# A change to a kernel

A Trainium2 kernel in Tile. Each change is traced through the code before it is run; then its result is given, and at the end why.

## The inputs

From the reference program:

~~~python
kernel_name = 'mk_decoder_postln_d1_seqx_r4_0f63d9'
~~~

The reference program's inputs, by name, type and shape:

~~~text
x: float32 [4, 512, 512]
ctx_1024: float32 [4, 512, 256]
L0_attn_Wq: float32 [512, 512]
L0_attn_Wk: float32 [512, 512]
L0_attn_Wv: float32 [512, 512]
L0_attn_Wo: float32 [512, 512]
L0_attn_rms_w: float32 [512]
L0_xattn_in_proj_w: float32 [512, 256]
L0_xattn_conv_w: float32 [512, 1, 4]
L0_xattn_conv_b: float32 [512]
L0_xattn_x_proj_w: float32 [48, 512]
L0_xattn_dt_proj_w: float32 [512, 16]
L0_xattn_dt_proj_b: float32 [512]
L0_xattn_A_log: float32 [512, 16]
L0_xattn_D: float32 [512]
L0_ffn_router_weight: float32 [64, 512]
L0_ffn_gate_up_proj: float32 [64, 512, 384]
L0_ffn_down_proj: float32 [64, 192, 512]
~~~

## The kernel

This version passes the check below. Parts that the changes do not touch are left out, as marked.

~~~python
from contextlib import ExitStack
import concourse.bass as bass
import concourse.tile as tile
from concourse import mybir
from concourse.bass import IndirectOffsetOnAxis
from concourse._compat import with_exitstack
F32 = mybir.dt.float32
F32R = mybir.dt.float32r
BF16 = mybir.dt.bfloat16
I32 = mybir.dt.int32
AF = mybir.ActivationFunctionType
ALU = mybir.AluOpType
PSUM = bass.MemoryType.PSUM
DRAM = bass.MemoryType.DRAM
B, T, E = 4, 512, 512
H, D = 16, 32
P = 128
NT = T // P
NK = E // P
DM = 256
NS = 16
NE = 64
CAP = 256
NTOK = B * T
FI = 192
ROWS = NTOK + CAP
XW = E + NE
NSLOT = NE * CAP
BIG = 32768.0
L1P = (0.5709343914455971, -0.437830540460525, 0.8083043568124023)
LEAD = 36
YA = (46,) + (36,) * 7
YP = (25, 25)
HOPA, HOPB = 18, 15
SLOTS = 2 * B * NS
RATE_F = (2.6, 3.4)
FS = (2, 5)
RING = 4
CTXB = 1
SCAT = 1
@with_exitstack
def kernel_body(ctx: ExitStack, tc: tile.TileContext, i: dict, out: bass.AP):
    nc = tc.nc
    def pool(name, bufs=1, space=None, stack=ctx):
        if space is None:
            return stack.enter_context(tc.tile_pool(name=name, bufs=bufs))
        return stack.enter_context(tc.tile_pool(name=name, bufs=bufs, space=space))
    dram = pool("dram", 1, DRAM)
    cp = pool("const")
    xext = dram.tile([ROWS, XW], F32, name="xext")
    ya = dram.tile([ROWS, E], F32, name="ya")
    slot_ids = dram.tile([NSLOT, 1], I32, name="slot_ids")
    ident = cp.tile([P, P], F32, name="ident")
    nc.sync.dma_start(ident, i["c_ident"])
    ph1 = ExitStack()
    slot_writes = mixer_body(tc, nc, i, pool, ph1, cp, ident, xext, ya, slot_ids)
    ph1.close()
    ffn_body(tc, nc, i, pool, ctx, cp, ident, xext, ya, slot_ids, out, slot_writes)
def rsqrt_steps(nc, pl, dst, var, eps, tag, n=1.0):
    w = dst.shape[-1]
    v = pl.tile([P, 2, w], F32, tag=tag + "v", name=tag + "v", bufs=2)
    y, q = v[:, 0, :], v[:, 1, :]
    nc.scalar.activation(y, var, AF.Ln, bias=eps, scale=1.0 / n)
    nc.scalar.activation(y, y, AF.Exp, scale=-0.5)
    yield
    nc.vector.scalar_tensor_tensor(q, var, n * 1e-5, y, ALU.add, ALU.mult)
    nc.vector.scalar_tensor_tensor(q, q, -0.5 / n, y, ALU.mult, ALU.mult)
    nc.vector.scalar_tensor_tensor(dst, q, 1.5, y, ALU.add, ALU.mult)
def drain(g, n=10**9):
    for _ in range(n):
        if next(g, "end") == "end":
            return
def after(tc, a, b, sync=True):
    kind = mybir.DependencyClass.Sync if sync else mybir.DependencyClass.NoSync
    tc.add_manual_dep(a.ins, b.ins.name, mybir.DependencyInfo(kind, mybir.DependencyReason.DATA), reason="order")
def unordered(tc, writes, x):
    for w in writes[1:]:
        tc.declare_no_dep(x.ins, w.ins, reason="rows differ")
    after(tc, x, writes[0])
    writes.append(x)
def silu(tc, nc, *args):
    xs = [nc.scalar.activation(dst, src, AF.Silu) for dst, src in args]
    y = nc.scalar.preload_act_table_set("natural_log_exp_and_others")
    return xs, y
HL = T // 2
SEG = HL + 1
def mixer_body(tc, nc, i, pool, st, cp, ident, xext, ya, slot_ids):
    w1 = pool("w1", 1, stack=st)
    sb = pool("sb1", 1, stack=st)
    ps = pool("ps1", 1, PSUM, stack=st)
    dram = pool("dram1", 1, DRAM, stack=st)
    xdram = dram.tile([B, NS, T], F32, name="xdram")
    def mm(name):
        return ps.tile([P, 512], F32, tag="mm", name=name, bufs=2)
    def ma(name):
        return ps.tile([P, 512], F32, tag="ma", name=name, bufs=1)
    turnn = [0]
    def mp(name, first=False):
        turnn[0] += 1
        if first and turnn[0] % 3:
            return ps.tile([P, 512], F32, tag="st", name=name, bufs=2)
        return ps.tile([P, 512], F32, tag="mp", name=name, bufs=1)
    ctxs = {}
    def load_ctx(b):
        for h in range(2):
            c = sb.tile([P, NT, P], F32, tag="ctx", name="ctx", bufs=CTXB)
            nc.sync.dma_start(c, i["ctx_1024"][b, :, h * P : (h + 1) * P].rearrange("(t p) e -> p t e", p=P))
            ctxs[b, h] = c
    def mf(name):
        return ps.tile([P, 512], F32, tag="mf", name=name, bufs=1)
    def wtile(name, shape, src, eng=None):
        t = w1.tile(shape, F32, name=name)
        (eng or nc.sync).dma_start(t, src)
        return t
    def wsplit(name, src):
        hi = w1.tile([P, NK, E], F32R, name=name + "h")
        lo = w1.tile([P, NK, E], F32R, name=name + "l")
        for k in range(0, NK, 2):
            raw = sb.tile([P, NK, SEG], F32, tag="db", name="raw", bufs=RING)
            raw = raw.rearrange("p k l -> p (k l)")[:, 0 : 2 * E].rearrange("p (k e) -> p k e", k=2)
            nc.sync.dma_start(raw, src[:, k : k + 2, :])
            nc.scalar.copy(hi[:, k : k + 2, :], raw)
            nc.gpsimd.tensor_tensor(lo[:, k : k + 2, :], raw, hi[:, k : k + 2, :].bitcast(F32), ALU.subtract)
        return hi, lo
    eps = w1.tile([P, 1], F32, name="eps")
    nc.vector.memset(eps, 1e-5)
    l1pb = w1.tile([P, 1], F32, name="l1pb")
    nc.vector.memset(l1pb, L1P[1])
    l1pt = w1.tile([P, 1], F32, name="l1pt")
    nc.vector.memset(l1pt, 200.0)
    ones1 = w1.tile([P, 1], F32, name="ones1")
    nc.vector.memset(ones1, 1.0)
    winT = w1.tile([P, 2, E], F32, name="winT")
    xpT = w1.tile([P, NK, 48], F32, name="xpT")
    rtT = w1.tile([P, NK, NE], F32, name="rtT")
    dtwS = w1.tile([80, E], F32R, name="dtwS")
    dtS = w1.tile([80, T], F32R, name="dtS")
    nc.gpsimd.memset(dtwS.bitcast(F32), 0.0)
    nc.gpsimd.memset(dtS.bitcast(F32), 0.0)
    def layernorm(dst, src, tmp, ssum, tag):
        ssq = sb.tile([P, 1], F32, tag=tag + "q", name="ssq", bufs=2)
        nc.scalar.activation(tmp, src, AF.Square, bias=ssum, scale=-float(E), accum_out=ssq)
        rs = sb.tile([P, 2], F32, tag=tag + "r", name="lnr", bufs=2)
        yield from rsqrt_steps(nc, sb, rs[:, 0:1], ssq, eps, tag, float(E) ** 3)
        nc.vector.tensor_scalar(rs[:, 1:2], ssum, -1.0 / E, rs[:, 0:1], ALU.mult, ALU.mult)
        yield
        nc.scalar.activation(dst, src, AF.Identity, bias=rs[:, 1:2], scale=rs[:, 0:1])
    def load_x(b, t):
        xt = sb.tile([P, E], F32, tag="xt", name="xt", bufs=3)
        nc.sync.dma_start(xt, i["x"][b, t * P : (t + 1) * P, :])
        xts[b, t] = xt
# ... lines 152 to 155 left out
    def attn_a(b, t):
# ... lines 157 to 161 left out
        xh = sb.tile([P, E], F32R, tag="xh", name="xh", bufs=1)
        nc.scalar.copy(xh, pt)
        yield
        xl = sb.tile([P, E], F32R, tag="xl", name="xl", bufs=1)
        nc.vector.tensor_tensor(xl, pt, xh.bitcast(F32), ALU.subtract)
        yield
        def proj(dst, w):
            n = 0
            for xj, wj in ((xh, w[0]), (xh, w[1]), (xl, w[0])):
                for k in range(NK):
                    nc.tensor.matmul(dst, xj[:, k * P : (k + 1) * P], wj[:, k, :], start=(n == 0), stop=(n == 3 * NK - 1))
                    n += 1
                    if n == 6:
                        yield
            yield
        rot = []
        for name, w in (("q", wq), ("k", wk)):
            pq = ma("p" + name)
            yield from proj(pq, w)
            r = sb.tile([P, H, 2, 16], F32, tag=name + "r", name=name + "r", bufs=1 + (name == "k"))
# ... lines 182 to 184 left out
            m2 = sb.tile([P, H, 2, 8], F32, tag="m2", name="m2", bufs=1)
# ... lines 186 to 194 left out
        v = sb.tile([P, E], F32, tag="v", name="v", bufs=1)
# ... lines 196 to 202 left out
        qT = sb.tile([P, E], F32, tag="qT", name="qT", bufs=1)
        nc.scalar.copy(qT, pt)
        qTd = None
        if t > 0:
            qTd = sb.tile([P, E], F32, tag="qTd", name="qTd", bufs=1)
# ... lines 208 to 213 left out
        kT = sb.tile([P, E], F32, tag="kT", name="kT", bufs=1)
# ... lines 215 to 220 left out
    def attn_b(b, t):
        kv = kvs.get(b)
        qT, qTd, kT, kd, v = qkvs.pop((b, t))
        pa = ps.tile([P, 512], F32, tag="pa", name="pa", bufs=1)
        def scores(hh):
            hs = slice(hh * 32, hh * 32 + 32)
            sc = mm("sc")
            for g in range(NK):
                gs = slice(g * P, (g + 1) * P)
                nc.tensor.matmul(sc[:, gs], kT[hs, gs], qT[hs, gs], start=True, stop=True, tile_position=(hh * 32, 0))
            return sc
        def decay(hh, sc):
            sm = sb.tile([P, 512], F32, tag="sm", name="sm", bufs=2)
            nc.vector.tensor_tensor(sm, sc, dmT[:, 4 * hh : 4 * hh + 4, :].rearrange("p h c -> p (h c)"), ALU.mult)
            return sm
        def intra(hh, sm):
            hs = slice(hh * 32, hh * 32 + 32)
            for g in range(NK):
                gs = slice(g * P, (g + 1) * P)
                h = 4 * g + hh
                nc.tensor.matmul(pa[hs, gs], v[:, h * 32 : h * 32 + 32], sm[:, gs],
                                 start=(t == 0 and g == 0), stop=True, skip_group_check=True, tile_position=(0, hh * 32))
# ... lines 243 to 262 left out
        sq = sb.tile([P, E], F32, tag="sm", name="sq", bufs=2)
        nc.scalar.activation(sq, pa, AF.Square)
        aT = sb.tile([P, E], F32, tag="aT", name="aT", bufs=1)
        nc.scalar.copy(aT, pa)
        if t < NT - 1:
            bdb = bdm.rearrange("p (o c) -> p o c", o=1).to_broadcast([P, NK, P])
            pk3 = pk.rearrange("p (g c) -> p g c", g=NK)
            if t == 0:
                kv = sb.tile([P, NK, P], F32, tag="kv", name="kv", bufs=1)
                nc.vector.tensor_tensor(kv, pk3, bdb, ALU.mult)
                kvs[b] = kv
            else:
                nkv = sb.tile([P, E], F32, tag="sm", name="nkv", bufs=2).rearrange("p (g c) -> p g c", g=NK)
                nc.vector.tensor_tensor(nkv, pk3, bdb, ALU.mult)
                nc.gpsimd.tensor_tensor(kv, kv, rck.rearrange("p (g o) -> p g o", o=1).to_broadcast([P, NK, P]), ALU.mult)
                nc.gpsimd.tensor_tensor(kv, kv, nkv, ALU.add)
        yield
        pss = mm("pss")
# ... lines 281 to 283 left out
        rstd = sb.tile([P, 1], F32, tag="rstd", name="rstd", bufs=2)
        rg = rsqrt_steps(nc, sb, rstd, pss[:, 0:1], eps, "rs", float(E))
        drain(rg, 1)
        po = mm("po")
        for k in range(NK):
            nc.tensor.matmul(po, aT[:, k * P : (k + 1) * P], wo[:, k, :], start=(k == 0), stop=(k == NK - 1))
            if k == 1:
                yield
        drain(rg)
        yield
        xr = xts.pop((b, t))
        if (b, t) in nextx:
            load_x(*nextx[b, t])
        xsum = sb.tile([P, 1], F32, tag="xsum", name="xsum", bufs=2)
        nc.vector.scalar_tensor_tensor(xr, po, rstd, xr, ALU.mult, ALU.add, accum_out=xsum)
        yield
        x1 = sb.tile([P, E], F32, tag="x1", name="x1", bufs=6)
        yield from layernorm(x1, xr, x1, xsum, "a")
        x1s[b, t] = x1
        yield
    us, cTs = {}, {}
    def prep(b):
        ctxT = sb.tile([P, 2, T], F32, tag="ctxT", name="ctxT", bufs=1)
        if b > 0:
            load_ctx(b)
        for h in range(2):
            c = ctxs.pop((b, h))
            pt = mp("pt_c", b == 0)
            for t in range(NT):
                nc.tensor.transpose(pt[:, t * P : (t + 1) * P], c[:, t, :], ident)
            yield
            nc.scalar.copy(ctxT[:, h, :], pt)
            yield
        u = sb.tile([P, NK, T], F32, tag="u", name="u", bufs=1)
        for k in range(NK):
            px = mp("px", b == 0)
            for h in range(2):
                nc.tensor.matmul(px, winT[:, h, k * P : (k + 1) * P], ctxT[:, h, :], start=(h == 0), stop=(h == 1))
            yield
            cv = u[:, k, :]
            nc.scalar.activation(cv, px, AF.Identity, bias=convb[:, k : k + 1], scale=convw[:, k, 3:4])
            yield
            for s in range(1, 4):
                nc.vector.scalar_tensor_tensor(cv[:, s:], px[:, : T - s], convw[:, k, 3 - s : 4 - s], cv[:, s:], ALU.mult, ALU.add)
            yield
        if b == 0:
            xs, y = silu(tc, nc, *((u[:, k, :], u[:, k, :]) for k in range(NK)))
            for x in xs:
                after(tc, y, x, sync=False)
            after(tc, nc.scalar.activation(aA, aA, AF.Exp), y, sync=False)
            nc.vector.tensor_scalar(aA, aA, -1.0, None, ALU.mult)
        else:
            silu(tc, nc, (u.rearrange("p k l -> p (k l)"), u.rearrange("p k l -> p (k l)")))
        yield
        pxd = mp("pxd", b == 0)
        for k in range(NK):
            nc.tensor.matmul(pxd[0:48, :], xpT[:, k, :], u[:, k, :], start=(k == 0), stop=(k == NK - 1))
        yield
        xd = sb.tile([P, NT, P], F32, tag="ctx", name="xd", bufs=CTXB)[0:48].rearrange("p t e -> p (t e)")
        nc.scalar.copy(xd, pxd[0:48, :])
        nc.scalar.copy(dtS[0:16, :], xd[0:16, :])
        nc.scalar.copy(dtS[64:80, :], xd[0:16, :])
        nc.vector.tensor_tensor(dtS[32:48, :], xd[0:16, :], dtS[0:16, :].bitcast(F32), ALU.subtract)
        nc.sync.dma_start(xdram[b], xd[16:32, :])
        yield
        pct = mp("pct", b == 0)
        for t in range(NT):
            nc.tensor.transpose(pct[:, t * 16 : (t + 1) * 16], xd[32:48, t * P : (t + 1) * P], ident[32:48, 32:48])
        yield
        cT = sb.tile([P, NT, NS], F32, tag="cT", name="cT", bufs=2)
        nc.scalar.copy(cT.rearrange("p t n -> p (t n)"), pct[:, 0 : NT * NS])
        us[b], cTs[b] = u, cT
        yield
    halves = {}
    def prep_half(b, h):
        u = us[b]
        cols = slice(h * HL, (h + 1) * HL)
        dt = sb.tile([P, NK, HL], F32, tag="dt", name="dt", bufs=2)
        dtu = sb.tile([P, NK, HL], F32, tag="dtu", name="dtu", bufs=2)
        for k in range(0, NK, 2):
            pd = mp("pd", (b, h) == (0, 0))
            for kk in (k, k + 1):
                nc.tensor.matmul(pd[:, (kk - k) * HL : (kk - k + 1) * HL], dtwS[:, kk * P : (kk + 1) * P], dtS[:, cols], start=True, stop=True)
            yield
            yield from softplus(dt[:, k : k + 2, :], pd.rearrange("p (k l) -> p k l", k=2), k)
# ... lines 369 to 371 left out
        for t in (2 * h, 2 * h + 1):
            ud = sb.tile([P, 2, HL], F32, tag="e", name="ud", bufs=1).rearrange("p k l -> p (k l)").rearrange("p (k l) -> p k l", k=NK)
# ... lines 374 to 380 left out
            a = sb.tile([P, E], F32, tag="acc", name="acc", bufs=6)
            nc.scalar.copy(a, pu)
            acc.append(a)
            if t % 2:
                halves[b, h] = (dt, dtu, acc)
            yield
    def softplus(dst, src, k):
        ax = sb.tile([P, 2, HL], F32, tag="ax", name="ax", bufs=1)
        e = sb.tile([P, 2, HL], F32, tag="e", name="e", bufs=1)
        pl = sb.tile([P, 2, HL], F32, tag="pl", name="pl", bufs=1)
        mk = sb.tile([P, 2, HL], mybir.dt.uint8, tag="mk", name="mk", bufs=1)
        for j in range(2):
            nc.scalar.activation(dst[:, j, :], src[:, j, :], AF.Relu, bias=dtb[:, k + j : k + j + 1])
            nc.scalar.activation(ax[:, j, :], src[:, j, :], AF.Abs, bias=dtb[:, k + j : k + j + 1])
        yield
        nc.scalar.activation(e, ax, AF.Exp, scale=-1.0)
        nc.scalar.activation(ax, e, AF.Ln, bias=1.0)
        nc.scalar.activation(pl, e, AF.Square, scale=L1P[0], bias=l1pb)
        nc.scalar.activation(mk, e, AF.Relu, scale=-1e4, bias=l1pt)
        yield
        nc.vector.scalar_tensor_tensor(pl, pl, L1P[2], e, ALU.add, ALU.mult)
        nc.vector.copy_predicated(ax, mk, pl)
        nc.vector.tensor_tensor(dst, ax, dst, ALU.add)
    load_ctx(0)
    win = sb.tile([P, NK, DM], F32, tag="u", name="win", bufs=1)
    nc.scalar.dma_start(win, i["L0_xattn_in_proj_w"].rearrange("(k p) n -> p k n", p=P))
    convw = wtile("convw", [P, NK, 4], i["L0_xattn_conv_w"].rearrange("(k p) o w -> p k (o w)", p=P), nc.scalar)
    convb = wtile("convb", [P, NK], i["L0_xattn_conv_b"].rearrange("(k p) -> p k", p=P))
    xpw = sb.tile([48, E], F32, tag="qT", name="xpw", bufs=1)
    nc.scalar.dma_start(xpw, i["L0_xattn_x_proj_w"])
    dtw = sb.tile([P, NK, 16], F32, tag="kT", name="dtw", bufs=1)
    nc.sync.dma_start(dtw, i["L0_xattn_dt_proj_w"].rearrange("(k p) n -> p k n", p=P))
    dtb = wtile("dtb", [P, NK], i["L0_xattn_dt_proj_b"].rearrange("(k p) -> p k", p=P), nc.scalar)
    aA = wtile("aA", [P, NK, NS], i["L0_xattn_A_log"].rearrange("(k p) n -> p k n", p=P))
    dD = wtile("dD", [P, NK], i["L0_xattn_D"].rearrange("(k p) -> p k", p=P), nc.scalar)
    for h in range(2):
# ... lines 417 to 433 left out
    wq = wsplit("wq", i["L0_attn_Wq"].rearrange("(k p) n -> p k n", p=P))
    cosT = wtile("cosT", [P, NT, 16], i["c_cos"], nc.scalar)
    sinT = wtile("sinT", [P, NT, 16], i["c_sin"], nc.scalar)
    wk = wsplit("wk", i["L0_attn_Wk"].rearrange("(k p) n -> p k n", p=P))
    wv = wsplit("wv", i["L0_attn_Wv"].rearrange("(k p) n -> p k n", p=P))
# ... lines 439 to 445 left out
    rt = sb.tile([NE, E], F32, tag="aT", name="rt", bufs=1)
    nc.scalar.dma_start(rt, i["L0_ffn_router_weight"])
    drain(prep(0))
    drain(prep_half(0, 0))
    for k in range(NK):
        nc.vector.tensor_scalar(wo[:, k, :], wo[:, k, :], rw[:, k : k + 1], None, ALU.mult)
    pt = mm("pt_rt")
    for k in range(NK):
        nc.tensor.transpose(pt[:, k * NE : (k + 1) * NE], rt[:, k * P : (k + 1) * P], ident[:NE, :NE])
    nc.scalar.copy(rtT.rearrange("p k n -> p (k n)"), pt[:, 0 : NK * NE])
    tri = w1.tile([P, P], BF16, name="tri")
    nc.gpsimd.dma_start(tri, i["c_tri"])
    onesb = w1.tile([P, P], BF16, name="onesb")
    nc.vector.memset(onesb, 1.0)
    ecol = wtile("ecol", [P, NE], i["c_ecol"])
    tokid = w1.tile([P, B * NT], I32, name="tokid")
    nc.gpsimd.iota(tokid, [[P, B * NT]], base=0, channel_multiplier=1)
    cnt = w1.tile([P, NE], BF16, name="cnt")
    nc.vector.memset(cnt, 0.0)
    ids0 = sb.tile([P, 2 * NE], I32, tag="sz", name="ids0", bufs=2)
    nc.gpsimd.iota(ids0, [[0, NE], [P, 2]], base=NTOK, channel_multiplier=1)
    slot_writes = [nc.sync.dma_start(slot_ids[:].rearrange("(p c) o -> p (c o)", p=P), ids0)]
    zero = sb.tile([P, E], F32, tag="sz", name="zero", bufs=2)
    nc.vector.memset(zero, 0.0)
    for r in range(CAP // P):
        rs = slice(NTOK + r * P, NTOK + (r + 1) * P)
        nc.sync.dma_start(xext[rs, 0:E], zero)
        nc.sync.dma_start(xext[rs, E:XW], zero[:, 0:NE])
        nc.sync.dma_start(ya[rs, :], zero)
    das = []
    for j in range(2):
        da = w1.tile([P, NK, SEG], F32, name=f"da{j}")
        nc.gpsimd.memset(da, 0.0)
        das.append(da)
    carry = w1.tile([P, NS, NK], F32, name="carry")
    bbs = {}
    dbs = {}
    def scan_bb(m):
        s, n = divmod(m, NS)
        b, h = divmod(s, 2)
        if n % 2 == 0 and m < SLOTS:
            bb = sb.tile([P, 2, HL], F32, tag="bb", name="bb", bufs=2)
            nc.sync.dma_start(bb, xdram[b, n : n + 2, h * HL : (h + 1) * HL].rearrange("(o n) l -> o n l", o=1).to_broadcast([P, 2, HL]))
            bbs[m // 2] = bb
    def scan_mul(m):
        s, n = divmod(m, NS)
        b, h = divmod(s, 2)
        dt, dtu, _ = halves[b, h]
        db = sb.tile([P, NK, SEG], F32, tag="db", name="db", bufs=RING)
        dbs[m] = db
        if h == 0:
            nc.gpsimd.memset(db[:, :, 0], 0.0)
        else:
            nc.gpsimd.tensor_copy(db[:, :, 0], carry[:, n, :])
        nc.gpsimd.tensor_tensor(db[:, :, 1:SEG], dtu, bbs[m // 2][:, n % 2 : n % 2 + 1, :].to_broadcast([P, NK, HL]), ALU.mult)
    def scan_exp(m, ks):
        s, n = divmod(m, NS)
        dt = halves[divmod(s, 2)][0]
        for k in ks:
            nc.scalar.activation(das[n % 2][:, k, 1:SEG], dt[:, k, :], AF.Exp, scale=aA[:, k, n : n + 1])
    def scan_run(m):
        n, h = m % NS, m // NS % 2
        db = dbs[m]
        flat = db.rearrange("p k l -> p (k l)")
        nc.vector.tensor_tensor_scan(flat, das[n % 2].rearrange("p k l -> p (k l)"), flat, 0.0, ALU.mult, ALU.add)
    psts = {}
    def scan_turn(m, j):
        s = dbs[m]
        if j == 0 and m // NS % 2 == 0:
            nc.gpsimd.tensor_copy(carry[:, m % NS, :], s[:, :, HL])
        pst = ps.tile([P, 512], F32, tag="st", name="pst", bufs=2)
        for k in range(NK):
            nc.tensor.transpose(pst[:, k * P : (k + 1) * P], s[:, k, 1 + j * P : 1 + (j + 1) * P], ident)
        psts[m, j] = pst
        if j == 1:
            del dbs[m]
    def scan_sum(m, j):
        s, n = divmod(m, NS)
        b, h = divmod(s, 2)
        acc = halves[b, h][2]
        nc.vector.scalar_tensor_tensor(acc[j], psts.pop((m, j)), cTs[b][:, 2 * h + j, n : n + 1], acc[j], ALU.mult, ALU.add)
    def finish(b, h):
        acc = halves[b, h][2]
        szs, pzs = [], []
        for t in (2 * h, 2 * h + 1):
            pz = mf("pz")
            for k in range(NK):
                nc.tensor.transpose(pz[:, k * P : (k + 1) * P], x1s[b, k][:, t * P : (t + 1) * P], ident)
            sz = sb.tile([P, E], F32, tag="sz", name="sz", bufs=2)
            szs.append(sz)
            yield
            if t % 2 == 0:
                nc.scalar.copy(sz, pz)
                pz = sz
            pzs.append(pz)
            yield
        silu(tc, nc, *zip(szs, pzs))
        yield
        for t in (2 * h, 2 * h + 1):
            x2, sz = acc[t - 2 * h], szs[t - 2 * h]
            nc.vector.tensor_tensor(x2, x2, sz, ALU.mult)
            xsum = sb.tile([P, 1], F32, tag="xsum2", name="xsum2", bufs=2)
            nc.vector.scalar_tensor_tensor(x2, x2, 1.0, x1s[b, t], ALU.mult, ALU.add, accum_out=xsum)
            yield
            yield from layernorm(x2, x2, sz, xsum, "b")
            yield
            r0 = b * T + t * P
            nc.sync.dma_start(xext[r0 : r0 + P, 0:E], x2)
            nc.sync.dma_start(ya[r0 : r0 + P, :], x2)
            pt = mf("pt_2")
            for k in range(NK):
                nc.tensor.transpose(pt[:, k * P : (k + 1) * P], x2[:, k * P : (k + 1) * P], ident)
            yield
            nc.scalar.copy(sz, pt)
            yield
            plg = mf("plg")
            for k in range(NK):
                nc.tensor.matmul(plg[:, 0:NE], sz[:, k * P : (k + 1) * P], rtT[:, k, :], start=(k == 0), stop=(k == NK - 1))
            yield
            wt = sb.tile([P, NE], F32, tag="wt", name="wt", bufs=2)
            yield from route(b, t, plg, wt)
            nc.sync.dma_start(xext[r0 : r0 + P, E:XW], wt)
            yield
    def route(b, t, plg, wt):
        def s64(name, dt=F32):
            return sb.tile([P, NE], dt, tag="r_" + name, name="r_" + name, bufs=1)
        lg = s64("lg")
        nc.vector.tensor_copy(lg, plg[:, 0:NE])
        m8 = sb.tile([P, 8], F32, tag="m8", name="m8", bufs=1)
        nc.vector.max(m8, lg)
        nm = sb.tile([P, 1], F32, tag="nm", name="nm", bufs=1)
# ... lines 577 to 583 left out
        se = sb.tile([P, 2], F32, tag="se", name="se", bufs=1)
        nc.scalar.activation(ex, lg, AF.Exp, bias=nm, accum_out=se[:, 0:1])
        pp = plg[:, NE : 2 * NE]
        nc.tensor.matmul(pp, tri, sel, start=True, stop=False)
        nc.tensor.matmul(pp, onesb, cnt, start=False, stop=True)
        yield
        rs = sb.tile([P, 2], F32, tag="rsm", name="rsm", bufs=1)
        nc.vector.reciprocal(rs[:, 0:1], se[:, 0:1])
        nc.vector.scalar_tensor_tensor(ex, ex, rs[:, 0:1], sel, ALU.mult, ALU.mult, accum_out=se[:, 1:2])
        nc.vector.reciprocal(rs[:, 1:2], se[:, 1:2])
        nc.vector.tensor_scalar(wt, ex, rs[:, 1:2], None, ALU.mult)
        yield
        nc.vector.tensor_tensor(cnt, cnt, sel, ALU.add)
        pos = rp
        nc.vector.tensor_copy(pos, pp)
        hi = lg
        nc.vector.tensor_scalar(hi, pos, 128.0, 1.0 - 128.0 * 128.0, ALU.is_ge, ALU.mult)
        ok = s64("ok")
        nc.vector.scalar_tensor_tensor(ok, pos, float(CAP), sel, ALU.is_lt, ALU.mult)
        nc.vector.scalar_tensor_tensor(hi, pos, 128.0, hi, ALU.mult, ALU.add)
        nc.vector.tensor_tensor(hi, ecol, hi, ALU.subtract)
        nc.vector.tensor_tensor(hi, hi, ok, ALU.mult)
        v8 = sb.tile([P, 8], F32, tag="v8", name="v8", bufs=1)
        nc.vector.max(v8, hi)
        rows = sb.tile([P, 8], I32, tag="rows", name="rows", bufs=3)
        nc.vector.tensor_scalar(rows, v8, -1.0, BIG, ALU.mult, ALU.add)
        scats.extend((rows, b * NT + t, k) for k in range(8))
    scats = []
    def scatter(n):
        for rows, j, k in scats[:n]:
            w = nc.gpsimd.indirect_dma_start(
                out=slot_ids[:], out_offset=IndirectOffsetOnAxis(ap=rows[:, k : k + 1], axis=0),
                in_=tokid[:, j : j + 1], in_offset=None, bounds_check=NSLOT - 1, oob_is_err=False)
            unordered(tc, slot_writes, w)
        del scats[:n]
    tiles = [(b, t) for b in range(B) for t in range(NT)]
    nextx.update(zip(tiles, tiles[2:]))
    def attn_all():
        yield from attn_a(*tiles[0])
        for j, bt in enumerate(tiles):
            gb = attn_b(*bt)
            ga = attn_a(*tiles[j + 1]) if j + 1 < len(tiles) else iter(())
            nb = 0
            for n in range(HOPA):
                drain(ga, 1)
                while nb < (n + 1) * HOPB / HOPA:
                    drain(gb, 1)
                    nb += 1
                yield
            drain(ga)
            drain(gb)
    def prep_all():
        for b in range(B):
            if b > 0:
                yield from prep(b)
                yield from prep_half(b, 0)
            yield from prep_half(b, 1)
    at = attn_all()
    pr = prep_all()
    fin = iter(())
    drain(at, LEAD)
    cn = [0, 0]
    with tc.manual_schedule():
        scan_bb(0)
        scan_mul(0)
        scan_exp(0, range(NK))
        for m in range(SLOTS + 1):
            s, n = divmod(m, NS)
            h = s % 2
            nf = 0
            if n == FS[h] and 0 < s:
                drain(fin)
                fin = finish(*divmod(s - 1, 2))
                nfin = 0
            def others(frac):
                if m == SLOTS:
                    return
                x = (n + frac) / NS
                while cn[0] < sum(YA[:s]) + YA[s] * x:
                    drain(at, 1)
                    cn[0] += 1
                while cn[1] < sum(YP[i % 2] for i in range(s)) + YP[h] * x:
                    drain(pr, 1)
                    cn[1] += 1
            if m % 2 == 0:
                scan_bb(m + 2)
            if m < SLOTS:
                scan_run(m)
            if m > 0:
                scan_turn(m - 1, 0)
                scan_turn(m - 1, 1)
            if m + 1 < SLOTS:
                scan_mul(m + 1)
                scatter(SCAT)
                scan_exp(m + 1, (0, 1))
            others(0.33)
            if m > 0:
                scan_sum(m - 1, 0)
            others(0.5)
            if m > 0:
                scan_sum(m - 1, 1)
            if s > 0 and n >= FS[h]:
                while nfin < RATE_F[h] * (n - FS[h] + 1):
                    drain(fin, 1)
                    nfin += 1
            if m + 1 < SLOTS:
                scan_exp(m + 1, (2, 3))
            others(1.0)
        drain(at)
        drain(fin)
        drain(finish(B - 1, 1))
        scatter(len(scats))
    return slot_writes
def ffn_body(tc, nc, i, pool, st, cp, ident, xext, ya, slot_ids, out, slot_writes):
    sb = pool("sb2", 1, stack=st)
    ps = pool("ps2", 1, PSUM, stack=st)
    ids = sb.tile([P, 2 * NE], I32, name="ids")
    ld = nc.sync.dma_start(ids, slot_ids[:].rearrange("(p c) o -> p (c o)", p=P))
    for w in slot_writes:
        after(tc, ld, w)
    gup = i["L0_ffn_gate_up_proj"]
    dwn = i["L0_ffn_down_proj"]
    NC2 = CAP // P
    raw, wts, rows, xts, pss, hs, outs, adds = {}, {}, {}, {}, {}, {}, {}, {}
    def load(e):
        wg = sb.tile([P, NK, 2 * FI], F32, tag="wg", name="wg", bufs=3)
        nc.sync.dma_start(wg, gup[e].rearrange("(k p) f -> p k f", p=P))
        wd = sb.tile([P, 2, E], F32, tag="wd", name="wd", bufs=3)
        nc.sync.dma_start(wd[:, 0, :], dwn[e, 0:P, :])
        nc.sync.dma_start(wd[0:64, 1, :], dwn[e, P:FI, :])
        raw[e] = (wg, wd)
    def gather(e, c):
        x = sb.tile([P, XW], F32, tag="xg", name="xg", bufs=8)
        nc.gpsimd.indirect_dma_start(
            out=x[:], out_offset=None, in_=xext[:],
            in_offset=IndirectOffsetOnAxis(ap=ids[:, 2 * e + c : 2 * e + c + 1], axis=0))
        rows[e, c] = x
    def wsplit(e, part):
        wg, wd = raw[e]
        if part == 0:
            gh = sb.tile([P, NK, 3, P], F32R, tag="gh", name="gh", bufs=2)
            gl = sb.tile([P, NK, 3, P], F32R, tag="gl", name="gl", bufs=2)
            dh = sb.tile([P, 2, E], F32R, tag="dh", name="dh", bufs=3)
            dl = sb.tile([P, 2, E], F32R, tag="dl", name="dl", bufs=3)
# ... lines 728 to 747 left out
    def turn(e):
        pt = []
        for k in range(NK):
            if k % 2 == 0:
                pt.append(ps.tile([P, 2, CAP], F32, tag="pt", name="pt", bufs=2))
            for c in range(NC2):
                nc.tensor.transpose(pt[-1][:, k % 2, c * P : (c + 1) * P], rows[e, c][:, k * P : (k + 1) * P], ident)
        xts[e] = pt
    def xsplit(e):
        pt = xts[e]
        xh = sb.tile([P, NK, CAP], F32R, tag="xh", name="xh", bufs=2)
        xl = sb.tile([P, NK, CAP], F32R, tag="xl", name="xl", bufs=2)
        for k in range(0, NK, 2):
            nc.scalar.copy(xh[:, k : k + 2, :], pt[k // 2])
            nc.vector.tensor_tensor(xl[:, k : k + 2, :], pt[k // 2], xh[:, k : k + 2, :].bitcast(F32), ALU.subtract)
        xts[e] = (xh, xl)
    def up(e, j):
        gh, gl = wts[e][0:2]
        xh, xl = xts[e]
        if j == 0:
            pg = ps.tile([P, 2, CAP], F32, tag="pg", name="pg", bufs=2)
            pm = ps.tile([P, 512], F32, tag="pm", name="pm", bufs=2)
            pss[e] = (pg, pm)
        pg, pm = pss[e]
        dst = (pg[:, 0, :], pg[:, 1, :], pm[:, 0:CAP])[j]
# ... lines 773 to 777 left out
    def act0(e):
        pg, pm = pss[e]
        s0 = sb.tile([P, CAP], F32, tag="s0", name="s0", bufs=2)
        nc.scalar.activation(s0, pg[:, 0, :], AF.Silu)
        h0 = sb.tile([P, CAP], F32, tag="h0", name="h0", bufs=2)
        nc.vector.tensor_tensor(h0, pg[:, 1, :], s0, ALU.mult)
        hs[e] = [h0]
    def act1(e):
        pg, pm = pss[e]
        s1 = sb.tile([P, CAP], F32, tag="s1", name="s1", bufs=2)
        nc.scalar.activation(s1[64:128, :], pm[0:64, 0:CAP], AF.Silu)
        h1 = sb.tile([P, CAP], F32, tag="h1", name="h1", bufs=2)
        nc.vector.tensor_tensor(h1[0:64, :], pm[64:128, 0:CAP], s1[64:128, :], ALU.mult)
        hs[e].append(h1)
    def hsplit0(e):
        h0 = hs[e][0]
        h0h = sb.tile([P, CAP], F32R, tag="h0h", name="h0h", bufs=2)
        h0l = sb.tile([P, CAP], F32R, tag="h0l", name="h0l", bufs=2)
        nc.scalar.copy(h0h, h0)
        nc.vector.tensor_tensor(h0l, h0, h0h.bitcast(F32), ALU.subtract)
        hs[e] = [h0h, h0l]
    def hsplit1(e):
        h1 = hs[e].pop()
        h1s = sb.tile([P, CAP], F32R, tag="h1s", name="h1s", bufs=2)
        nc.scalar.copy(h1s[0:64, :], h1[0:64, :])
        nc.vector.tensor_tensor(h1s[64:128, :], h1[0:64, :], h1s[0:64, :].bitcast(F32), ALU.subtract)
        hs[e].append(h1s)
    def down(e, c):
        dh, dl = wts[e][2:4]
        h0h, h0l, h1s = hs[e]
        cs = slice(c * P, (c + 1) * P)
        po = ps.tile([P, E], F32, tag="po", name="po", bufs=2)
        nc.tensor.matmul(po, h0h[:, cs], dh[:, 0, :], start=True, stop=False)
        nc.tensor.matmul(po, h0h[:, cs], dl[:, 0, :], start=False, stop=False)
        nc.tensor.matmul(po, h0l[:, cs], dh[:, 0, :], start=False, stop=False)
        nc.tensor.matmul(po, h1s[:, cs], dh[:, 1, :], start=False, stop=False)
        nc.tensor.matmul(po, h1s[0:64, cs], dl[0:64, 1, :], start=False, stop=True)
        outs[e, c] = po
    def scatter(e, c):
        yo = sb.tile([P, E], F32, tag="yo", name="yo", bufs=6)
        nc.scalar.activation(yo, outs.pop((e, c)), AF.Copy, scale=rows.pop((e, c))[:, E + e : E + e + 1])
        w = nc.gpsimd.indirect_dma_start(
            out=ya[:], out_offset=IndirectOffsetOnAxis(ap=ids[:, 2 * e + c : 2 * e + c + 1], axis=0),
            in_=yo[:], in_offset=None, compute_op=ALU.add, bounds_check=ROWS - 1, oob_is_err=True)
        adds[e, c] = w
        if e > 0:
            if c == 1:
                tc.declare_no_dep(w.ins, adds[e, 0].ins, reason="rows differ")
            for cc in range(NC2):
                after(tc, w, adds[e - 1, cc])
# ... lines 828 to 835 left out
    eps = sb.tile([P, 1], F32, name="eps2")
    nc.vector.memset(eps, 1e-5)
    tc.keep_in_program_order(nc.scalar.preload_act_table_set("natural_log_exp_and_others"))
    G = 4
    yv = ya[0:NTOK, :].rearrange("(g c p) d -> g p c d", p=P, c=G)
    ov = out.rearrange("b t d -> (b t) d").rearrange("(g c p) d -> g p c d", p=P, c=G)
    fin = []
    for g in range(NTOK // (G * P)):
        a = sb.tile([P, G, E], F32, tag="fa", name="fa", bufs=4)
# ... lines 845 to 848 left out
    for g, a in enumerate(fin):
        mv = sb.tile([P, G, 2], F32, tag="mv", name="mv", bufs=2)
        for c in range(G):
            st6 = sb.tile([P, 6], F32, tag="st6", name="st6", bufs=4)
            nc.vector.bn_stats(st6, a[:, c, :])
            nc.vector.bn_aggr(mv[:, c, :], st6)
        r = sb.tile([P, G], F32, tag="lnr", name="lnr", bufs=2)
        drain(rsqrt_steps(nc, sb, r, mv[:, :, 1], eps, "ln"))
        nb = sb.tile([P, G], F32, tag="lnb", name="lnb", bufs=2)
        nc.vector.scalar_tensor_tensor(nb, mv[:, :, 0], -1.0, r, ALU.mult, ALU.mult)
        o = sb.tile([P, G, E], F32, tag="fo", name="fo", bufs=2)
# ... lines 860 to 865 left out
_INS = ["x", "ctx_1024", "L0_attn_Wq", "L0_attn_Wk", "L0_attn_Wv", "L0_attn_Wo", "L0_attn_rms_w",
# ... lines 867 to 869 left out
_OUTS = [((4, 512, 512), "float32")]
# ... lines 871 to 899 left out
def _build(nc, inputs):
    import numpy as np
    arrays, aps = {}, {}
    consts = _consts()
    for name in _INS + list(consts):
        a = np.ascontiguousarray(consts[name] if name in consts else inputs[name])
        arrays[f"in_{name}_dram"] = a
        aps[name] = nc.dram_tensor(f"in_{name}_dram", a.shape, mybir.dt.from_np(a.dtype), kind="ExternalInput").ap()
    outs = [nc.dram_tensor(f"out_{j}_dram", s, mybir.dt.from_np(np.dtype(d)), kind="ExternalOutput").ap()
            for j, (s, d) in enumerate(_OUTS)]
    with tile.TileContext(nc) as tc:
        kernel_body(tc, aps, *outs)
    return arrays
def kernel(**inputs):
    import concourse.bacc as bacc
    from concourse.bass_utils import run_bass_kernel_spmd
    nc = bacc.Bacc("TRN2", target_bir_lowering=False, num_devices=1)
    arrays = _build(nc, inputs)
    r = run_bass_kernel_spmd(nc, [arrays], core_ids=[0])
    return r.results[0]["out_0_dram"]
~~~

## The check

Each version is built for the chip and then run in the instruction-level simulator with its race detector on. The run must end, and the outputs must be finite and agree with the reference within bounds. A version can fail by a data race, a semaphore race, a deadlock, NaN or inf, wrong values, a read of memory that it has not written, or a refusal by the build. The simulator fills memory that was never written with NaN and refuses most reads of bytes that still belong to an earlier tile. Tile gives a tile its slot at its first write; tiles of one tag take their slots in the order in which the code first writes them, while other ready work may be reordered; a deadlock over slots is found when the kernel is built. The race detector takes semaphore waits and drains, with what follows from them, as order. Queue order serves between TensorE's matmuls and transposes, except in the row-tile case below; on another engine it does not order a compute instruction's write after an earlier compute instruction's read, whatever the distance. It also counts as data races, when nothing orders them, two engines on one PSUM bank and 32-partition quadrant, reads included; two matmuls from different row tiles of one tiling mode into one bank and quadrant; and two Pool instructions in which different Q7 cores both read or both write the same 16 partitions, the cores being counted from each operand's start partition. A wait on an engine's compute instruction covers its earlier compute instructions. Most reads of SBUF or PSUM bytes last written under another tensor's name are refused, padding included.

## Change 1, to the kernel above

~~~diff
--- before.py
+++ after.py
@@ -1,9 +1,11 @@
+import heapq
 from contextlib import ExitStack
 import concourse.bass as bass
 import concourse.tile as tile
 from concourse import mybir
 from concourse.bass import IndirectOffsetOnAxis
 from concourse._compat import with_exitstack
+from concourse.tensor_handle import Tile as tile_handle
 F32 = mybir.dt.float32
 F32R = mybir.dt.float32r
 BF16 = mybir.dt.bfloat16
@@ -56,6 +58,137 @@
     slot_writes = mixer_body(tc, nc, i, pool, ph1, cp, ident, xext, ya, slot_ids)
     ph1.close()
     ffn_body(tc, nc, i, pool, ctx, cp, ident, xext, ya, slot_ids, out, slot_writes)
+class Op:
+    def __init__(self, engine, fn, cost, late):
+        self.engine, self.fn, self.cost, self.late = engine, fn, cost, late
+        self.preds, self.succs = {}, []
+class Recorder:
+    QUEUES = ("tensor", "vector", "scalar", "gpsimd", "sync")
+    CROSS, SAME, DMA_START, DMA_DONE, DMA_RATE = 200.0, 60.0, 650.0, 1050.0, 360.0
+    def __init__(self, nc):
+        self.nc, self.ops, self.tiles, self.slots, self.dma = nc, [], {}, {}, {}
+        for q in self.QUEUES:
+            setattr(self, q, Queue(self, q))
+    @staticmethod
+    def region(x):
+        x = x if isinstance(x, bass.AP) else x[:]
+        size = mybir.dt.size(x.dtype)
+        t = x.tensor
+        width = 1
+        for d in t.shape[1:]:
+            width *= d
+        lo, (p, hi) = x.offset, (x.ap[0][1], x.offset)
+        for s, c in x.ap[1:]:
+            hi += s * (c - 1)
+        if isinstance(t, tile_handle) and t.space != DRAM:
+            width = width * mybir.dt.size(t.dtype) // size
+            p0 = lo // width
+            return t, p0, p0 + p - 1, lo % width * size, (lo % width + hi - lo) * size
+        hi += x.ap[0][0] * (p - 1)
+        return t, 0, 0, lo * size, hi * size
+    def add(self, engine, fn, reads, writes, cost, late=None):
+        op = Op(engine, fn, cost, late)
+        n = len(self.ops)
+        self.ops.append(op)
+        for x, w in [(x, False) for x in reads] + [(x, True) for x in writes]:
+            t, *box = self.region(x)
+            if t.name not in self.tiles:
+                self.tiles[t.name] = ([], set())
+                if isinstance(t, tile_handle) and t.space != DRAM:
+                    line = self.slots.setdefault(t.tag, [])
+                    if len(line) >= t.tag_meta.bufs:
+                        old = line[-t.tag_meta.bufs]
+                        for q in self.tiles[old][1]:
+                            self.edge(q, n)
+                        self.tiles[old] = (None, self.tiles[old][1])
+                    line.append(t.name)
+            log, users = self.tiles[t.name]
+            keep = []
+            for q, qw, qb in log:
+                over = qb[0] <= box[1] and box[0] <= qb[1] and qb[2] <= box[3] and box[2] <= qb[3]
+                if over and q != n and (w or qw):
+                    self.edge(q, n)
+                if not (w and box[0] <= qb[0] and qb[1] <= box[1] and box[2] <= qb[2] and qb[3] <= box[3]):
+                    keep.append((q, qw, qb))
+            keep.append((n, w, box))
+            self.tiles[t.name] = (keep, users)
+            users.add(n)
+        return op
+    def edge(self, q, n):
+        if q != n and q not in self.ops[n].preds:
+            a, b = self.ops[q], self.ops[n]
+            same = a.engine == b.engine and a.late is None
+            b.preds[q] = 0.0 if a.late is not None else (self.SAME if same and a.engine != "tensor" else 0.0 if same else self.CROSS)
+            a.succs.append(n)
+    def order(self):
+        ops = self.ops
+        left = [len(o.preds) for o in ops]
+        ready = [0.0] * len(ops)
+        wait, can = ({q: [] for q in self.QUEUES} for _ in range(2))
+        free = dict.fromkeys(self.QUEUES, 0.0)
+        start, dma, times = [0.0] * len(ops), 0.0, [0.0]
+        for n, o in enumerate(ops):
+            if not o.preds:
+                heapq.heappush(wait[o.engine], (0.0, n))
+        while times:
+            now = heapq.heappop(times)
+            for q in self.QUEUES:
+                while wait[q] and wait[q][0][0] <= now:
+                    heapq.heappush(can[q], heapq.heappop(wait[q])[1])
+                if free[q] > now or not can[q]:
+                    continue
+                n = heapq.heappop(can[q])
+                o = ops[n]
+                start[n], done = now, now + o.cost
+                free[q] = done
+                heapq.heappush(times, done)
+                if o.late is not None:
+                    dma = max(dma, done + self.DMA_START) + o.late / self.DMA_RATE
+                    done = dma + self.DMA_DONE
+                for s in o.succs:
+                    ready[s] = max(ready[s], done + ops[s].preds[n])
+                    left[s] -= 1
+                    if not left[s]:
+                        heapq.heappush(wait[ops[s].engine], (ready[s], s))
+                        heapq.heappush(times, ready[s])
+        assert not any(left)
+        return sorted(range(len(ops)), key=lambda n: (start[n], n))
+    def issue(self):
+        for n in self.order():
+            self.ops[n].ins = self.ops[n].fn()
+class Queue:
+    def __init__(self, rec, engine):
+        self.rec, self.engine = rec, engine
+    def __getattr__(self, name):
+        def call(*args, **kw):
+            fn = getattr(getattr(self.rec.nc, self.engine), name)
+            aps = [x for x in (*args, *kw.values()) if isinstance(x, (bass.AP, tile_handle))]
+            writes = [aps[0]] + [kw[k] for k in ("accum_out",) if k in kw]
+            cost, late = self.price(name, args, kw, aps)
+            return self.rec.add(self.engine, lambda: fn(*args, **kw), aps[1:], writes, cost, late)
+        return call
+    def price(self, name, args, kw, aps):
+        def width(x):
+            n = 1
+            for d in x.shape[1:]:
+                n *= d
+            return n
+        n = width(aps[0])
+        far = any((x if isinstance(x, bass.AP) else x[:]).tensor.space == PSUM for x in aps[1:])
+        if name == "dma_start":
+            x = aps[0] if aps[0].tensor.space != DRAM else aps[1]
+            return (475.0, n * aps[0].shape[0] * 4.0)
+        if self.engine == "tensor":
+            n = width(aps[2] if name == "matmul" else aps[0])
+            rows = {F32: 4, F32R: 1, BF16: 1}[aps[1].dtype]
+            return (2 if name == "transpose" else rows) * n / 2.4 + 2, None
+        if self.engine == "vector":
+            n = max(n, width(aps[1]) if len(aps) > 1 else 0)
+            return 68 + n / 0.96 + 60 * far * (name == "scalar_tensor_tensor") + 60 * ("accum_out" in kw), None
+        if self.engine == "scalar":
+            tail = [x for k, x in kw.items() if isinstance(x, (bass.AP, tile_handle))]
+            return (112 if far else 154) + n / 1.4 + 63 * len(tail), None
+        return 77 + 2.17 * n if name == "tensor_tensor" else 40.0 + n / 4, None
 def rsqrt_steps(nc, pl, dst, var, eps, tag, n=1.0):
     w = dst.shape[-1]
     v = pl.tile([P, 2, w], F32, tag=tag + "v", name=tag + "v", bufs=2)
@@ -70,21 +203,25 @@
     for _ in range(n):
         if next(g, "end") == "end":
             return
-def after(tc, a, b, sync=True):
-    kind = mybir.DependencyClass.Sync if sync else mybir.DependencyClass.NoSync
-    tc.add_manual_dep(a.ins, b.ins.name, mybir.DependencyInfo(kind, mybir.DependencyReason.DATA), reason="order")
+def after(tc, a, b):
+    dep = mybir.DependencyInfo(mybir.DependencyClass.Sync, mybir.DependencyReason.DATA)
+    tc.add_manual_dep(a.ins, b.ins.name, dep, reason="order")
 def unordered(tc, writes, x):
     for w in writes[1:]:
         tc.declare_no_dep(x.ins, w.ins, reason="rows differ")
     after(tc, x, writes[0])
     writes.append(x)
-def silu(tc, nc, *args):
-    xs = [nc.scalar.activation(dst, src, AF.Silu) for dst, src in args]
-    y = nc.scalar.preload_act_table_set("natural_log_exp_and_others")
-    return xs, y
+def silu(rec, *args):
+    act = rec.nc.scalar
+    def fn():
+        for dst, src in args:
+            act.activation(dst, src, AF.Silu)
+        return act.preload_act_table_set("natural_log_exp_and_others")
+    rec.add("scalar", fn, [src for _, src in args], [dst for dst, _ in args], 2600.0 + 500.0 * len(args))
 HL = T // 2
 SEG = HL + 1
 def mixer_body(tc, nc, i, pool, st, cp, ident, xext, ya, slot_ids):
+    nc = Recorder(nc)
     w1 = pool("w1", 1, stack=st)
     sb = pool("sb1", 1, stack=st)
     ps = pool("ps1", 1, PSUM, stack=st)
@@ -101,11 +238,10 @@
             return ps.tile([P, 512], F32, tag="st", name=name, bufs=2)
         return ps.tile([P, 512], F32, tag="mp", name=name, bufs=1)
     ctxs = {}
-    def load_ctx(b):
-        for h in range(2):
-            c = sb.tile([P, NT, P], F32, tag="ctx", name="ctx", bufs=CTXB)
-            nc.sync.dma_start(c, i["ctx_1024"][b, :, h * P : (h + 1) * P].rearrange("(t p) e -> p t e", p=P))
-            ctxs[b, h] = c
+    def load_ctx(b, h):
+        c = sb.tile([P, NT, P], F32, tag="ctx", name="ctx", bufs=CTXB)
+        nc.sync.dma_start(c, i["ctx_1024"][b, :, h * P : (h + 1) * P].rearrange("(t p) e -> p t e", p=P))
+        ctxs[b, h] = c
     def mf(name):
         return ps.tile([P, 512], F32, tag="mf", name=name, bufs=1)
     def wtile(name, shape, src, eng=None):
@@ -305,12 +441,14 @@
     def prep(b):
         ctxT = sb.tile([P, 2, T], F32, tag="ctxT", name="ctxT", bufs=1)
         if b > 0:
-            load_ctx(b)
+            load_ctx(b, 0)
         for h in range(2):
             c = ctxs.pop((b, h))
             pt = mp("pt_c", b == 0)
             for t in range(NT):
                 nc.tensor.transpose(pt[:, t * P : (t + 1) * P], c[:, t, :], ident)
+            if h == 0:
+                load_ctx(b, 1)
             yield
             nc.scalar.copy(ctxT[:, h, :], pt)
             yield
@@ -326,14 +464,11 @@
             for s in range(1, 4):
                 nc.vector.scalar_tensor_tensor(cv[:, s:], px[:, : T - s], convw[:, k, 3 - s : 4 - s], cv[:, s:], ALU.mult, ALU.add)
             yield
+        flat = u.rearrange("p k l -> p (k l)")
+        silu(nc, (flat, flat))
         if b == 0:
-            xs, y = silu(tc, nc, *((u[:, k, :], u[:, k, :]) for k in range(NK)))
-            for x in xs:
-                after(tc, y, x, sync=False)
-            after(tc, nc.scalar.activation(aA, aA, AF.Exp), y, sync=False)
+            nc.scalar.activation(aA, aA, AF.Exp)
             nc.vector.tensor_scalar(aA, aA, -1.0, None, ALU.mult)
-        else:
-            silu(tc, nc, (u.rearrange("p k l -> p (k l)"), u.rearrange("p k l -> p (k l)")))
         yield
         pxd = mp("pxd", b == 0)
         for k in range(NK):
@@ -401,7 +536,7 @@
         nc.vector.scalar_tensor_tensor(pl, pl, L1P[2], e, ALU.add, ALU.mult)
         nc.vector.copy_predicated(ax, mk, pl)
         nc.vector.tensor_tensor(dst, ax, dst, ALU.add)
-    load_ctx(0)
+    load_ctx(0, 0)
     win = sb.tile([P, NK, DM], F32, tag="u", name="win", bufs=1)
     nc.scalar.dma_start(win, i["L0_xattn_in_proj_w"].rearrange("(k p) n -> p k n", p=P))
     convw = wtile("convw", [P, NK, 4], i["L0_xattn_conv_w"].rearrange("(k p) o w -> p k (o w)", p=P), nc.scalar)
@@ -464,7 +599,10 @@
     nc.vector.memset(cnt, 0.0)
     ids0 = sb.tile([P, 2 * NE], I32, tag="sz", name="ids0", bufs=2)
     nc.gpsimd.iota(ids0, [[0, NE], [P, 2]], base=NTOK, channel_multiplier=1)
-    slot_writes = [nc.sync.dma_start(slot_ids[:].rearrange("(p c) o -> p (c o)", p=P), ids0)]
+    slot_writes = []
+    def fill():
+        slot_writes.append(nc.nc.sync.dma_start(slot_ids[:].rearrange("(p c) o -> p (c o)", p=P), ids0))
+    nc.add("sync", fill, [ids0], [slot_ids[:]], 475.0, 65536.0)
     zero = sb.tile([P, E], F32, tag="sz", name="zero", bufs=2)
     nc.vector.memset(zero, 0.0)
     for r in range(CAP // P):
@@ -539,7 +677,7 @@
                 pz = sz
             pzs.append(pz)
             yield
-        silu(tc, nc, *zip(szs, pzs))
+        silu(nc, *zip(szs, pzs))
         yield
         for t in (2 * h, 2 * h + 1):
             x2, sz = acc[t - 2 * h], szs[t - 2 * h]
@@ -605,16 +743,17 @@
         nc.vector.tensor_tensor(hi, hi, ok, ALU.mult)
         v8 = sb.tile([P, 8], F32, tag="v8", name="v8", bufs=1)
         nc.vector.max(v8, hi)
-        rows = sb.tile([P, 8], I32, tag="rows", name="rows", bufs=3)
+        rows = sb.tile([P, 8], I32, tag="rows", name="rows", bufs=5)
         nc.vector.tensor_scalar(rows, v8, -1.0, BIG, ALU.mult, ALU.add)
         scats.extend((rows, b * NT + t, k) for k in range(8))
     scats = []
     def scatter(n):
         for rows, j, k in scats[:n]:
-            w = nc.gpsimd.indirect_dma_start(
-                out=slot_ids[:], out_offset=IndirectOffsetOnAxis(ap=rows[:, k : k + 1], axis=0),
-                in_=tokid[:, j : j + 1], in_offset=None, bounds_check=NSLOT - 1, oob_is_err=False)
-            unordered(tc, slot_writes, w)
+            def fn(rows=rows, j=j, k=k):
+                unordered(tc, slot_writes, nc.nc.gpsimd.indirect_dma_start(
+                    out=slot_ids[:], out_offset=IndirectOffsetOnAxis(ap=rows[:, k : k + 1], axis=0),
+                    in_=tokid[:, j : j + 1], in_offset=None, bounds_check=NSLOT - 1, oob_is_err=False))
+            nc.add("gpsimd", fn, [rows[:, k : k + 1], tokid[:, j : j + 1], slot_ids[:]], [], 1040.0)
         del scats[:n]
     tiles = [(b, t) for b in range(B) for t in range(NT)]
     nextx.update(zip(tiles, tiles[2:]))
@@ -643,56 +782,57 @@
     fin = iter(())
     drain(at, LEAD)
     cn = [0, 0]
+    scan_bb(0)
+    scan_mul(0)
+    scan_exp(0, range(NK))
+    for m in range(SLOTS + 1):
+        s, n = divmod(m, NS)
+        h = s % 2
+        nf = 0
+        if n == FS[h] and 0 < s:
+            drain(fin)
+            fin = finish(*divmod(s - 1, 2))
+            nfin = 0
+        def others(frac):
+            if m == SLOTS:
+                return
+            x = (n + frac) / NS
+            while cn[0] < sum(YA[:s]) + YA[s] * x:
+                drain(at, 1)
+                cn[0] += 1
+            while cn[1] < sum(YP[i % 2] for i in range(s)) + YP[h] * x:
+                drain(pr, 1)
+                cn[1] += 1
+        if m % 2 == 0:
+            scan_bb(m + 2)
+        if m < SLOTS:
+            scan_run(m)
+        if m > 0:
+            scan_turn(m - 1, 0)
+            scan_turn(m - 1, 1)
+        if m + 1 < SLOTS:
+            scan_mul(m + 1)
+            scatter(SCAT)
+            scan_exp(m + 1, (0, 1))
+        others(0.33)
+        if m > 0:
+            scan_sum(m - 1, 0)
+        others(0.5)
+        if m > 0:
+            scan_sum(m - 1, 1)
+        if s > 0 and n >= FS[h]:
+            while nfin < RATE_F[h] * (n - FS[h] + 1):
+                drain(fin, 1)
+                nfin += 1
+        if m + 1 < SLOTS:
+            scan_exp(m + 1, (2, 3))
+        others(1.0)
+    drain(at)
+    drain(fin)
+    drain(finish(B - 1, 1))
+    scatter(len(scats))
     with tc.manual_schedule():
-        scan_bb(0)
-        scan_mul(0)
-        scan_exp(0, range(NK))
-        for m in range(SLOTS + 1):
-            s, n = divmod(m, NS)
-            h = s % 2
-            nf = 0
-            if n == FS[h] and 0 < s:
-                drain(fin)
-                fin = finish(*divmod(s - 1, 2))
-                nfin = 0
-            def others(frac):
-                if m == SLOTS:
-                    return
-                x = (n + frac) / NS
-                while cn[0] < sum(YA[:s]) + YA[s] * x:
-                    drain(at, 1)
-                    cn[0] += 1
-                while cn[1] < sum(YP[i % 2] for i in range(s)) + YP[h] * x:
-                    drain(pr, 1)
-                    cn[1] += 1
-            if m % 2 == 0:
-                scan_bb(m + 2)
-            if m < SLOTS:
-                scan_run(m)
-            if m > 0:
-                scan_turn(m - 1, 0)
-                scan_turn(m - 1, 1)
-            if m + 1 < SLOTS:
-                scan_mul(m + 1)
-                scatter(SCAT)
-                scan_exp(m + 1, (0, 1))
-            others(0.33)
-            if m > 0:
-                scan_sum(m - 1, 0)
-            others(0.5)
-            if m > 0:
-                scan_sum(m - 1, 1)
-            if s > 0 and n >= FS[h]:
-                while nfin < RATE_F[h] * (n - FS[h] + 1):
-                    drain(fin, 1)
-                    nfin += 1
-            if m + 1 < SLOTS:
-                scan_exp(m + 1, (2, 3))
-            others(1.0)
-        drain(at)
-        drain(fin)
-        drain(finish(B - 1, 1))
-        scatter(len(scats))
+        nc.issue()
     return slot_writes
 def ffn_body(tc, nc, i, pool, st, cp, ident, xext, ya, slot_ids, out, slot_writes):
     sb = pool("sb2", 1, stack=st)
~~~

### Trace

1. The hunks in order.
- Imports: `heapq` and a tile handle class.
- `Op`, `Recorder`, `Queue`: every engine call of `mixer_body` is logged, then replayed in an order found by a small timing model.
- `after` loses its NoSync form. `silu` becomes one recorded scalar op that ends with the table preload.
- `mixer_body` rebinds `nc` to the recorder. `load_ctx(b, h)` loads one half, tag `ctx`, one slot.
- `prep`: the second half's load moves behind the first half's transposes. One silu serves all of `u`.
- `fill` and `scatter` become closures. Tag `rows` goes from 3 to 5 buffers.
- The scan loop leaves `manual_schedule`, and only `nc.issue()` runs inside it.

2. Context loads. Does the recorder see an old tile used after its successor? At replacement it sets `self.tiles[old] = (None, ...)`, so a later access of the old tile would iterate over None. With `CTXB = 1` the order is now: load h=0, its transposes, load h=1, its transposes, `xd` (same tag), the `pct` transposes, then the next `load_ctx(b, 0)`. Each successor is recorded after the last use of its predecessor. Closed by the moved `load_ctx(b, 1)`.

3. `rows`. Scatters are recorded later than the write of `rows`, one per slot from `scatter(SCAT)`. Two tiles give 16 scatters over 16 slots, so the backlog is a few tiles. At most four tiles are pending, at the end, where `finish(B - 1, 1)` records two more before `scatter(len(scats))`, and five buffers exceed that. The cost is 2 × 32 bytes per partition. Closes.

4. `slot_ids`. `fill` is recorded as writing `slot_ids[:]`; each scatter is recorded as reading it. That gives an edge from fill to every scatter, so `writes[0]` exists when `unordered` runs. The real waits come from `after(tc, x, writes[0])` and, in `ffn_body`, from the loop over `slot_writes`, the same list object, filled by then. Closes.

5. Region boxes. A strided write such as `db[:, :, 0]` gets a box covering gaps, and covered log entries are dropped. Could an edge be lost? A dropped entry overlaps the new write, so it already gave that write an edge, and anything later that overlaps it also overlaps the write's box. Order follows transitively.

6. Slot edges. The lines are `if t.name not in self.tiles:` and, under it, `for q in self.tiles[old][1]: self.edge(q, n)`. Only the op that first touches the new tile waits for the old tile's users. A second op on the new tile gets edges only from overlapping boxes. Does every later op overlap the first one? Accumulating matmuls into one region do. Writes to disjoint columns do not.

7. Places with disjoint columns: `scores` (four column groups), `scan_turn` (four transposes), `pt_c`, `intra`, and `pd` in `prep_half`. `pd` has tag `mp` with `bufs=1`, except for early `first` tiles that go to `st`. Its two matmuls write `pd[:, (kk - k) * HL : (kk - k + 1) * HL]`, bytes 0 to 1023 and 1024 to 2047. Boxes are [0, 1020] and [1024, 2044]: no overlap, no edge between them.

8. Predecessors of the second matmul. It reads `dtwS[:, kk * P : (kk + 1) * P]` and `dtS[:, cols]`. `dtwS` is set up once; `dtS` is written in `prep(b)` by two scalar copies and a vector subtract, over all T columns, so both halves h are ready together. Its write has no edge to older `mp` tiles. It therefore becomes ready as soon as `dtS` is.

9. Trip b = 1. Call the tiles A = pd(h=0, k=0), B = pd(h=0, k=2), then the `mp` tiles of the rest of that half if they use it (some lines are left out), and F = pd(h=1, k=0). The matmuls are A0, A1, B2, B3, F0, F1.
- A0 waits for users of the preceding `mp` tile, the `cT` copy of `pct` among them.
- B2 waits for the Relu and Abs on A plus 200 ns.
- F0 waits for the preceding `mp` tile of h=0.
- A1, B3 and F1 wait for `dtS` alone.

10. Does index priority hold F1 back? `order` pops the lowest index from `can`, but only ready ops are there, and there is no lookahead limit: the whole program is recorded first. B2 cannot be ready until A0 and A1 have run, a cross delay of 200 ns has passed, four scalar activations have run, and 200 ns more have passed. Each activation costs about 112 + 256/1.4 + 63 = 358 ns, so over 1.8 µs pass. In that span the tensor queue issues any ready op; F1 costs 256/2.4 + 2 = 109 ns. F1 goes before B2 unless lower-index tensor work is ready without a gap for all that time. The scan gives eight transposes of 109 ns per slot, against about 2.3 µs of Pool multiply (77 + 2.17 × 1024) and 1.04 µs of scatter per slot when one is due. The tensor queue thus has gaps from the scan. Attention fills some, but the same exposure recurs for each b, and for A1 and B3 against a late A0.

11. What does the replay do? `issue` calls the functions in sorted start order under `manual_schedule`, so F1 stands before B2 on TensorE. Could the early write merely wait? The earlier code's `load_ctx(b)` wrote the second `ctx` tile before the first one's transposes, and the sync queue simply waited, because those transposes were on another queue. Here the waited-for work is on the same queue.

12. The cycle. F1 is the first write of F and needs the single `mp` slot. Whether A or B holds it, its release needs its readers. If B holds it through B3, the Relu and Abs on B also need B2. B2 lies behind F1 on TensorE, whose matmuls, by the Trainium skill's TensorE page, start and complete in program order. F1 waits for B's release, the release for the activation, the activation for B2, and B2 for F1. If A still holds the slot, B3 ahead of A0 closes the same ring one tile earlier.

13. The model does not notice: `assert not any(left)` tests only recorded edges, and the missing edges are not recorded.

14. Other places. `intra` has the same gap: with `start=(t == 0 and g == 0)`, g=1 running ahead of g=0 would add onto stale `pa`. That needs `pa` still held, so it is less exposed. `scan_turn` is mostly paced by the Pool multiply. `silu` keeps activation and preload in one closure, so nothing comes between them.

15. Weighing. Loads, rows and slot writes close. The slot edge on the first access alone leaves half of each `pd` free to run ahead by many slots, and a one-slot PSUM tag on an in-order queue turns that into a ring. The forecast is a deadlock over slots, most likely found by the build; the reorderings that would change values come after it. The remaining doubt is that the exact replay order depends on the model's timing.

Verdict before the run: it deadlocks (chance of passing: 23 in 100).

### Result

The version deadlocked.

~~~text
DeadlockException: Deadlock detected!
Tile pq_168 (needed by I-1803, InstMatmult from kernel.py::168) is waiting for a slot of tag 'ma' of pool 'ps1' (bufs=1); all of that tag's slots are held by pt_x_180.
If the tiles on a line above must be live at the same time, raise bufs= for their tag or give some of them another tag.
  line 1057, in kernel: arrays = _build(nc, inputs)
  line 1050, in _build: with tile.TileContext(nc) as tc:
~~~

## Trying a fix

Step 6 found it: only a tile's first recorded access gets slot edges. Here pt_x_180, likely a tile of disjoint transposes in the left-out lines, took the single 'ma' slot before pq_168's matmul I-1803. Every access needs those edges; step 14's PSUM start order gets whole-tile boxes.

~~~diff
--- before.py
+++ after.py
@@ -68,4 +68,5 @@
     def __init__(self, nc):
         self.nc, self.ops, self.tiles, self.slots, self.dma = nc, [], {}, {}, {}
+        self.prior = {}
         for q in self.QUEUES:
             setattr(self, q, Queue(self, q))
@@ -82,4 +83,6 @@
             hi += s * (c - 1)
         if isinstance(t, tile_handle) and t.space != DRAM:
+            if t.space == PSUM:
+                return t, 0, P - 1, 0, 2047
             width = width * mybir.dt.size(t.dtype) // size
             p0 = lo // width
@@ -99,8 +102,9 @@
                     if len(line) >= t.tag_meta.bufs:
                         old = line[-t.tag_meta.bufs]
-                        for q in self.tiles[old][1]:
-                            self.edge(q, n)
+                        self.prior[t.name] = self.tiles[old][1]
                         self.tiles[old] = (None, self.tiles[old][1])
                     line.append(t.name)
+            for q in self.prior.get(t.name, ()):
+                self.edge(q, n)
             log, users = self.tiles[t.name]
             keep = []
~~~

Every access of a successor now follows every user of the tile it replaces, so no more than bufs tiles of a tag are open in the replay. Whole PSUM boxes keep a bank's writes in recorded order, start flags included. All edges run from lower to higher index, so no ring can form among them. No space is added. The remaining risk is a race or wrong value that the deadlock hid, for instance among Pool operations. Chance of passing: 80 in 100.

The patched version passed the check.

The run confirms that the recorder's order now builds and passes; the patched version was not run on a chip. By the code, the slot edges on every access remove the fault for tiles in SBUF and PSUM alike. The whole-tile PSUM boxes would also order a PSUM tile's later writes behind its first, which already had the slot edges, so this run does not show which hunk cleared tag `ma`. With the slot edges in place, the boxes add more order than the fault needs and give up replaying disjoint columns of one PSUM tile out of recorded order; the start-flag benefit is not proven. What fills `pt_x_180` stays a guess at left-out lines.

## Why change 1 failed

A tile's slot passes on as a whole, so in the fixed order of one engine no access of the new tile may stand before a use of the tile it replaces. The recorder put `self.edge(q, n)` under `if t.name not in self.tiles:`, and `order`, with no lookahead limit, could then start a later op of a new tile first.

Before the change the scan loop's calls went into `tc.manual_schedule()` in code order. What came before it, `drain(at, LEAD)` included, was left to Tile, which keeps the first writes of one tag's tiles in code order. Either way these tiles were first written in the order in which the code writes them.

On a chip. The build stops while the instructions are being ordered, so no program exists and nothing reaches a chip.

The trace in hindsight. The forecast of a deadlock was right. Step 6 decided it, and step 13 holds: `assert not any(left)` cannot see an edge that was never recorded.

The site differs. Steps 9 to 12 build the ring on `pd` and tag `mp`, while the message reports tag `ma`; no run shows the `mp` ring. The `pt_x` lines are left out, so step 7 could not list them. Its list also misses printed tiles filled in disjoint columns: in PSUM `pct`, `pt_rt`, `pz`, `pt_2`, and `plg` with `pp`, and in SBUF, for instance, `ctxT`, `u`, `dt` and `ax`.

Recounted, 358 ns, 109 ns and about 2.3 µs hold. Step 10's tensor gaps were an estimate; the result settles step 15's doubt for tag `ma`, where the replay order did reach a deadlock. Step 14's `intra` gap is closed in the patched version, though no run showed it doing harm.

To carry over. When a kernel is re-ordered by its own dependency recorder, check that every access to a reused slot, not only the first one recorded, waits for the previous tile's users, above all where a tile is filled by several ops on disjoint columns.
